# A change to a kernel

A Trainium2 kernel in raw Bass. Each change is traced through the code before it is run; then its result is given, and at the end why.

## The inputs

From the reference program:

~~~python
kernel_name = 'mk_cond_resid_d4_seqx_r8_6bd789'
~~~

The reference program's inputs, by name, type and shape:

~~~text
x: float32 [8, 128, 512]
itok_B_3_7: int32 [8]
pos_BxS: int32 [8, 128]
itok_B_0_7: int32 [8]
itok_B_0_23: int32 [8]
mask_BxS_bf1: bool [8, 128]
L0_cond_weight: float32 [8, 512, 512]
L1_cond_wq: float32 [512, 4096]
L1_cond_wk: float32 [512, 1024]
L1_cond_wv: float32 [512, 1024]
L1_cond_wo: float32 [4096, 512]
L1_cond_aq: float32 [8, 512, 16]
L1_cond_bq: float32 [8, 16, 4096]
L1_cond_ak: float32 [8, 512, 16]
L1_cond_bk: float32 [8, 16, 1024]
L1_cond_av: float32 [8, 512, 16]
L1_cond_bv: float32 [8, 16, 1024]
L1_cond_ao: float32 [8, 4096, 16]
L1_cond_bo: float32 [8, 16, 512]
L2_cond_A: float32 [8, 512, 16]
L2_cond_B: float32 [8, 16, 512]
L3_cond_W: float32 [512, 512]
L3_cond_b: float32 [512]
L3_cond_lora_As: float32 [32, 512, 16]
L3_cond_lora_Bs: float32 [32, 16, 512]
~~~

## The kernel

This version passes the check below. Parts that the changes do not touch are left out, as marked.

~~~python
from contextlib import ExitStack
import numpy as np
import concourse.bass as bass
from concourse import mybir
P = 128
F32 = mybir.dt.float32
F32R = mybir.dt.float32r
I32 = mybir.dt.int32
U8 = mybir.dt.uint8
ALU = mybir.AluOpType
ACT = mybir.ActivationFunctionType
NEG = -1.0e30
MAGIC = 1.5 * 2.0**23
TWO_PI = 2.0 * float(np.pi)
PI_A = 6.28125
PI_B = float(np.float32(np.floor((TWO_PI - PI_A) * 2.0**20) / 2.0**20))
PI_C = TWO_PI - PI_A - PI_B
PI_LIMIT = 3.1415925
THETA = 500000.0
HEAD_DIM = 128
R_PACK = 16
LORA_SCALE = 2.0
def program(nc, x, lora_ids, pos, attn_ids, slot_ids, mask, w0, wq, wk, wv, wo, aq, bq, ak, bk, av, bv, ao, bo,
            l2a, l2b, w3, b3, l3a, l3b, ident_c, causal_c, rope_c, gather_c, twin_c, out):
    B, T, HID = x.shape
    KC = HID // P
    D = P
    KVH = wk.shape[1] // D
    G = wq.shape[1] // wk.shape[1]
    R = aq.shape[2]
    NT = B * T
    assert R == R_PACK and KC * R * 2 == P
    HALF = B // 2
    HT = HALF * T
    PAIRS = B // 2
    GW = G * D
# ... lines 37 to 42 stand in the diff
    whole = ExitStack()
    with whole:
        def sb(ctx, name, shape, dt=F32):
            return ctx.enter_context(nc.sbuf_tensor(name, shape, dt))
        def ps(ctx, name, shape, dt=F32):
            return ctx.enter_context(nc.psum_tensor(name, shape, dt))
        def sem(ctx, name):
            return ctx.enter_context(nc.semaphore(name))
        def project(pe, bank, w_hi, w_lo, b_pack, ax, cols, half):
# ... lines 52 to 56 left out
            for pair in range(PAIRS // 2):
                n = half * PAIRS // 2 + pair
                last = pe.matmul(bank[:, pair * 2 * T:(pair + 1) * 2 * T], b_pack[:, n, cols],
                                 ax[:, n * 2 * T:(n + 1) * 2 * T], start=False, stop=(pair == PAIRS // 2 - 1))
            return last
# ... lines 62 to 76 stand in the diff
        l3a_in = sem(whole, "l3a_in")
        attn = ExitStack()
        attn.__enter__()
# ... lines 80 to 85 left out
        blk_hi = [sb(attn, "blk_hi0", [P, KC, GW], F32R)]
        blk_lo = [sb(attn, "blk_lo0", [P, KC, GW], F32R)]
        blk_b = [sb(attn, "blk_b0", [P, PAIRS, GW], F32R)]
        VB = KVH * D // GW
        UNITS = B
        assert VB * GW == KVH * D and GW // D * 2 == UNITS and KC + PAIRS == UNITS
        def load_block(dma, n, w_in, b_in):
            kind, j = ((1, n), (0, n - VB), (2, 0))[min(n // VB, 2)]
            cols = slice(j * GW, (j + 1) * GW)
            dma.dma_start(raw_w[:, :, :], (wk, wv, wq)[kind][:, cols].rearrange("(c p) n -> p c n", p=P)).then_inc(w_in, 16)
            src = (bq_sel if kind == 2 else bkv_sel[:, :, kind, :]).rearrange("(c two) r n -> two r c n", two=2)[:, :, :, cols]
            for quad in range(4):
# ... lines 98 to 107 stand in the diff
        with ExitStack() as c:
            w0_raw = [sb(c, f"w0_raw{i}", [P, KC, HID]) for i in range(2)]
            xt_hi = [sb(c, f"xt_hi{i}", [P, KC * T], F32R) for i in range(2)]
            xt_lo = [sb(c, f"xt_lo{i}", [P, KC * T], F32R) for i in range(2)]
            wt_hi = [sb(c, f"wt_hi{i}", [P, KC, HID], F32R) for i in range(2)]
            wt_lo = [sb(c, f"wt_lo{i}", [P, KC, HID], F32R) for i in range(2)]
            pos_i = sb(c, "pos_i", [P, NT], I32)
            ang = sb(c, "ang", [P, NT])
            turns = sb(c, "turns", [P, NT])
            rope_cols = sb(c, "rope_cols", [P, 3])
            mask_u8 = sb(c, "mask_u8", [P, NT], U8)
            causal = sb(c, "causal", [P, T])
            a_raw = sb(c, "a_raw", [P, B, KC, 3, R])
            a_hi = [sb(c, f"a_hi{i}", [P, KC, 3, R], F32R) for i in range(2)]
            a_lo = [sb(c, f"a_lo{i}", [P, KC, 3, R], F32R) for i in range(2)]
            axn = [sb(c, f"axn{i}", [P, 3, 4, 2, R], F32R) for i in range(2)]
            ps_ring = [ps(c, f"ps_ring{i}", [P, HID]) for i in range(3)]
            ps_y = [ps(c, f"ps_y{i}", [P, HID]) for i in range(2)]
            ps_x1 = ps(c, "ps_x1", [P, KC, T])
            ps_a = ps(c, "ps_a", [P, 3, R])
            ps_at = ps(c, "ps_at", [P, 3, T])
            ids_in = sem(c, "ids_in")
            consts_in = sem(c, "consts_in")
# ... lines 131 to 137 stand in the diff
            raw_b_in = sem(c, "raw_b_in")
            raw_hi_done = sem(c, "raw_hi_done")
            raw_lo_done = sem(c, "raw_lo_done")
# ... lines 141 to 152 left out
            ax_ready = sem(c, "ax_ready")
# ... lines 154 to 157 left out
            sines = sem(c, "sines")
            TILES = 1 + KC
            with nc.Block() as block:
                @block.sync
                def _(sp):
                    for n, ids in enumerate((lora_ids, attn_ids, slot_ids)):
                        sp.dma_start(id_rows[:, n, :], ids.rearrange("(a b) -> a b", a=1)).then_inc(ids_in, 16)
# ... lines 165 to 167 left out
                    for b in range(B):
                        a = sp.value_load(id_rows[0:1, 0, b:b + 1], min_val=0, max_val=w0.shape[0] - 1)
                        if b >= 2:
                            sp.wait_ge(tile_ready, TILES * (b - 1))
                        sp.dma_start(w0_raw[b % 2][:, :, :],
# ... lines 173 to 178 stand in the diff
                @block.gpsimd
                def _(pool):
                    pool.dma_start(pos_i[:, :], pos.rearrange("b t -> (b t)").partition_broadcast(P)).then_inc(tables_in, 16)
                    pool.dma_start(mask_u8[:, :], mask.rearrange("b t -> (b t)").partition_broadcast(P)).then_inc(tables_in, 16)
# ... lines 183 to 194 stand in the diff
                        a = pool.value_load(id_rows[0:1, 1, b:b + 1], min_val=0, max_val=bq.shape[0] - 1)
                        pick = bass.DynSlice(a, 1)
                        pool.dma_start(bq_sel[b:b + 1], bq[pick]).then_inc(gathered, 16)
                        pool.dma_start(ao_sel[b:b + 1], ao[pick]).then_inc(gathered, 16)
                    pool.wait_ge(tables_in, 64)
                    pool.wait_ge(gathered, 2 * B * 16)
                @block.tensor
                def _(pe):
                    def transposes(b):
# ... lines 204 to 206 left out
                        for j in range(TILES):
# ... lines 208 to 212 left out
                            for n in range(KC):
                                src = res[:, b, n * P:(n + 1) * P] if j == 0 else w0_raw[b % 2][:, n, (j - 1) * P:j * P]
                                mm = pe.matmul(ps_ring[m % 3][:, n * P:(n + 1) * P], src, ident[:, :], start=True, stop=True)
                            mm.then_inc(tile_ready, 1)
                    def product(b):
# ... lines 218 to 221 left out
                        for k in range(KC):
                            pe.wait_ge(tile_lo_done, TILES * b + k + 2)
                            row = slice(k * T, (k + 1) * T)
                            pe.matmul(ps_y[i][:, :], xt_hi[i][:, row], wt_hi[i][:, k, :], start=(k == 0), stop=False)
                            pe.matmul(ps_y[i][:, :], xt_hi[i][:, row], wt_lo[i][:, k, :], start=False, stop=False)
                            mm = pe.matmul(ps_y[i][:, :], xt_lo[i][:, row], wt_hi[i][:, k, :], start=False, stop=(k == KC - 1))
                        mm.then_inc(y_ready, 1)
                    def turn_x1(b):
# ... lines 230 to 232 left out
                        for k in range(KC):
                            mm = pe.matmul(ps_x1[:, k, :], res[:, b, k * P:(k + 1) * P], ident[:, :], start=True, stop=True)
                        mm.then_inc(x1t_ready, 1)
                    def adapters(b):
# ... lines 237 to 242 left out
                        for k in range(KC):
                            pe.matmul(ps_a[:, :, :], x1t_hi[:, k, cols], a_hi[i][:, k, :, :], start=(k == 0), stop=False)
                            pe.matmul(ps_a[:, :, :], x1t_hi[:, k, cols], a_lo[i][:, k, :, :], start=False, stop=False)
                            mm = pe.matmul(ps_a[:, :, :], x1t_lo[:, k, cols], a_hi[i][:, k, :, :], start=False, stop=(k == KC - 1))
                        mm.then_inc(ax_ready, 1)
                    def turn_ax(b):
# ... lines 249 to 253 left out
                        for n in range(3):
                            mm = pe.matmul(ps_at[:, n, :], axn[b % 2][:, n, :, :, :].rearrange("p a b r -> p (a b r)"),
# ... lines 256 to 270 left out
                def _(act):
# ... lines 272 to 279 left out
                                           ACT.Copy).then_inc(tile_hi_done, 1)
                    def split_x1(b):
# ... lines 282 to 292 stand in the diff
                        cols = slice(b * T, (b + 1) * T)
                        for n, dst in enumerate((axt[0], axt[1], axt_v)):
# ... lines 295 to 298 left out
                    for b in range(B + 3):
# ... lines 300 to 302 left out
                            split_x1(b - 1)
                        if 1 <= b <= B:
# ... lines 305 to 320 stand in the diff
                @block.vector
                def _(dve):
                    def split(b):
                        i = b % 2
                        for j in range(TILES):
# ... lines 326 to 328 left out
                            dve.tensor_tensor(lo, ps_ring[m % 3][:, :], hi.bitcast(F32), ALU.subtract).then_inc(tile_lo_done, 1)
                    def add(b):
                        dve.wait_ge(y_ready, b + 1)
                        dve.tensor_tensor(res[:, b, :], ps_y[b % 2][:, :], res[:, b, :], ALU.add).then_inc(x1_done, 1)
                    def split_x1(b):
                        dve.wait_ge(x1t_hi_done, b + 1)
                        cols = slice(b * T, (b + 1) * T)
                        dve.tensor_tensor(x1t_lo[:, :, cols], ps_x1[:, :, :], x1t_hi[:, :, cols].bitcast(F32),
                                          ALU.subtract).then_inc(x1t_lo_done, 1)
                    def split_a(b):
                        dve.wait_ge(a_hi_done, b + 1)
                        dve.tensor_tensor(a_lo[b % 2][:, :, :, :], a_raw[:, b, :, :, :], a_hi[b % 2][:, :, :, :].bitcast(F32),
                                          ALU.subtract).then_inc(a_lo_done, 1)
                    def pack_ax(b):
                        i = b % 2
                        dve.wait_ge(zeroed, i + 1)
                        dve.wait_ge(ax_ready, b + 1)
                        if b >= 2:
                            dve.wait_ge(axt_ready, b - 1)
                        for quad in (0, 2):
                            dve.tensor_copy(axn[i][:, :, quad, i, :], ps_a[:, :, :]).then_inc(axn_done, 1)
                        dve.wait_ge(axn_done, 4 * b + 2)
                        for quad in (1, 3):
                            dve.tensor_tensor(axn[i][:, :, quad, i, :], ps_a[:, :, :],
                                              axn[i][:, :, 0, i, :].bitcast(F32), ALU.subtract).then_inc(axn_done, 1)
                    steps = [0]
                    def step(instruction):
# ... lines 356 to 374 stand in the diff
                        step(dve.tensor_scalar(sin_t[:, :], sin_t[:, :], rope_cols[:, 2:3], None, ALU.mult))
                    def mask_table():
                        mb = maskbias[:, :, :].rearrange("p b t -> p (b t)")
# ... lines 378 to 383 stand in the diff
                    for b in range(B + 3):
# ... lines 385 to 415 stand in the diff
            blk_b.append(sb(c, "blk_b1", [P, PAIRS, GW], F32R))
            v_hi = [sb(c, f"v_hi{i}", [P, GW], F32R) for i in range(2)]
# ... lines 418 to 424 left out
            raw_hi_done = sem(c, "raw_hi_done2")
            raw_lo_done = sem(c, "raw_lo_done2")
# ... lines 427 to 435 left out
            with nc.Block() as block:
# ... lines 437 to 478 left out
                def _(dve):
                    low = slice(P // 2, P)
                    for n in range(BLOCKS * UNITS):
                        blk, u = divmod(n, UNITS)
                        if n < VU:
                            dve.wait_ge(v_hi_done, n + 1)
                            dve.tensor_tensor(v_lo[n % 2][:, :], ps_p[n % 4][:, :], v_hi[n % 2][:, :].bitcast(F32),
                                              ALU.subtract).then_inc(v_lo_done, 1)
                        else:
# ... lines 488 to 492 left out
                            dve.tensor_tensor(k_cos[half][:, :], ps_p[n % 4][:, :], cos_t[:, tok], ALU.mult).then_inc(k_mult, 1)
                            for to, at in ((0, 64), (64, 0)):
                                dve.tensor_tensor(k_sin[half][to:to + 64, :], ps_p[n % 4][at:at + 64, :], sin_t[to:to + 64, tok],
                                                  ALU.mult).then_inc(k_mult, 1)
                        i = (blk + 1) % 2
                        dve.wait_ge(raw_hi_done, n + 1)
                        if u < KC:
                            dve.tensor_tensor(blk_lo[i][:, u, :], raw_w[:, u, :], blk_hi[i][:, u, :].bitcast(F32),
                                              ALU.subtract).then_inc(raw_lo_done, 1)
                        else:
                            p = u - KC
                            dve.tensor_tensor(blk_b[i][low, p, :], raw_b[low, p, :], blk_b[i][low, p, :].bitcast(F32),
# ... lines 505 to 510 stand in the diff
                        if m >= 2:
                            pool.wait_ge(k_out[i], 16 * (m // 2))
                        pool.tensor_tensor(kr[i][:, :], k_cos[i][:, :], k_sin[i][:, :], ALU.add).then_inc(k_done, 1)
                @block.tensor
                def _(pe):
                    for n in range(BLOCKS * UNITS):
                        blk, u = divmod(n, UNITS)
                        i = blk % 2
                        if u == 0 and blk >= 1:
                            pe.wait_ge(raw_lo_done, UNITS * blk)
# ... lines 521 to 536 left out
        with ExitStack() as c:
# ... lines 538 to 542 left out
            ao_pack = sb(c, "ao_pack", [P, B, G, 2, R], F32R)
# ... lines 544 to 557 left out
            ot_hi = sb(c, "ot_hi", [P, G * T], F32R)
            ot_lo = sb(c, "ot_lo", [P, G * T], F32R)
# ... lines 560 to 564 left out
            ps_ao = ps(c, "ps_ao", [P, 512])
# ... lines 566 to 593 left out
            out_ready = sem(c, "out_ready")
            res_done = sem(c, "res_done")
            axo_done = sem(c, "axo_done")
# ... lines 597 to 601 left out
            with nc.Block() as block:
                @block.sync
                def _(sp):
# ... lines 605 to 655 left out
                    slots(KVH - 2, False, False)
                    sp.wait_ge(wq_lo_done, G * (KVH - 1))
                    sp.dma_start(raw_w[:, :, :], w3.rearrange("(c p) i -> p c i", p=P)).then_inc(w3_in, 16)
# ... lines 659 to 667 stand in the diff
                        sp.dma_start(l2a_sel[:, :, b, :], l2a[bass.DynSlice(a, 1)].rearrange("a (c p) r -> p (a c) r", p=P)).then_inc(l2_in, 16)
                    for b in range(B):
                        a = sp.value_load(id_rows[0:1, 2, b:b + 1], min_val=0, max_val=l3a.shape[0] - 1)
                        sp.dma_start(l3a_sel[:, :, b, :], l3a[bass.DynSlice(a, 1)].rearrange("a (c p) r -> p (a c) r", p=P)).then_inc(l3a_in, 16)
                @block.scalar
                def _(act):
                    def wq_hi_part(g, h):
                        act.wait_ge(wq_in, 16 * g)
                        cols = slice(h * D, (h + 1) * D)
                        act.activation(wq_hi[:, :, cols], wq_raw[:, :, cols], ACT.Copy).then_inc(wq_hi_done, 1)
# ... lines 678 to 680 left out
                    def wo_hi_part(g):
# ... lines 682 to 685 left out
                        act.activation(ao_pack[:, :, :, 0, :], ao_raw[:, :, :, :], ACT.Copy).then_inc(ao_hi_done, 1)
# ... lines 687 to 691 left out
                    def ot(t, i):
                        act.wait_ge(o_ready, t + 1)
                        if i is None or i >= 1:
                            act.wait_ge(out_ready, t)
# ... lines 696 to 752 left out
                def _(dve):
                    def rotate(n, half):
# ... lines 755 to 759 left out
                        for to, at in ((0, 64), (64, 0)):
                            dve.tensor_tensor(qs[to:to + 64, :], ps_q[at:at + 64, :], sin_t[to:to + 64, tok],
                                              ALU.mult).then_inc(q_mult, 1)
                    def bq_lo_part(n, p):
                        dve.wait_ge(bq_hi_done, n)
                        lo = slice(P // 2, P)
                        dve.tensor_tensor(bq_pack[lo, p, :], bq_raw[lo, p, :], bq_pack[lo, p, :].bitcast(F32),
                                           ALU.subtract).then_inc(bq_lo_done, 1)
                    def wo_lo_part(g):
                        for h in range(G):
                            dve.wait_ge(wo_hi_done, G * g + h + 1)
                            dve.tensor_tensor(wo_lo[:, h, :], wo_raw[:, h, :], wo_hi[:, h, :].bitcast(F32), ALU.subtract).then_inc(wo_lo_done, 1)
                        dve.wait_ge(ao_hi_done, g + 1)
                        dve.tensor_tensor(ao_pack[:, :, :, 1, :], ao_raw[:, :, :, :], ao_pack[:, :, :, 0, :].bitcast(F32),
                                          ALU.subtract).then_inc(ao_lo_done, 1)
                    def pt(t):
                        dve.wait_ge(pt_hi_done, t + 1)
                        dve.tensor_tensor(pt_lo[:, :], ps_t[:, :], pt_hi[:, :].bitcast(F32), ALU.subtract).then_inc(pt_lo_done, 1)
                    def ot(t):
                        dve.wait_ge(ot_hi_done, t + 1)
                        dve.tensor_tensor(ot_lo[:, :], ps_o[:, :], ot_hi[:, :].bitcast(F32), ALU.subtract).then_inc(ot_lo_done, 1)
# ... lines 781 to 790 stand in the diff
                            i = b % 2
                            dve.wait_ge(s_ready, t + 1)
                            if not first or b >= 1:
                                dve.wait_ge(exp_done, t)
                            dve.memset(gate[:, :], 0.0)
                            for h in range(G):
                                m = dve.tensor_tensor_reduce(out=sm[:, h, :], in0=ps_s[:, h, :], in1=maskbias[:, b, :], scale=-1.0,
                                                             scalar=3.0e38, op0=ALU.add, op1=ALU.min, accum_out=nmax[i][:, h:h + 1])
# ... lines 799 to 827 left out
                def _(pe):
# ... lines 829 to 835 left out
                    def scores(t, g, b):
# ... lines 837 to 841 left out
                        at = (b % HALF) * T
                        for h in range(G):
                            mm = pe.matmul(ps_s[:, h, :], qt[:, half, h, at:at + T], kt[:, b * T:(b + 1) * T], start=True, stop=True)
                        mm.then_inc(s_ready, 1)
                    def turn(t, b):
# ... lines 847 to 849 left out
                        for h in range(G):
                            mm = pe.matmul(ps_t[:, h * T:(h + 1) * T], prob[b % 2][:, h, :], ident[:, :], start=True, stop=True)
                        mm.then_inc(t_ready, 1)
# ... lines 853 to 860 left out
                    def outputs(t, g, b):
# ... lines 862 to 866 left out
                        for h in range(G):
                            q = slice(h * T, (h + 1) * T)
# ... lines 869 to 878 stand in the diff
                            scores(t, g, b)
                            if b < HALF:
                                queries(t + G, 1, b, None if first else (G * g, PAIRS * g))
                            elif not last:
                                queries(t + G, 0, b - HALF, (G * g + b - HALF + 1, PAIRS * g + 2))
                            if not first or b >= 1:
# ... lines 885 to 898 left out
        with ExitStack() as c:
            bo_pack = sb(c, "bo_pack", [P, PAIRS, HID], F32R)
            axo_pack = sb(c, "axo_pack", [P, B, T], F32R)
            w3t_hi = sb(c, "w3t_hi", [P, KC, HID], F32R)
            w3t_lo = sb(c, "w3t_lo", [P, KC, HID], F32R)
            l2b_hi = sb(c, "l2b_hi", [P, KC, PAIRS, 4, 2 * R], F32R)
            l2b_lo = sb(c, "l2b_lo", [P, KC, PAIRS, 4, 2 * R], F32R)
            l3a_hi = sb(c, "l3a_hi", [P, KC, PAIRS, 4, 2 * R], F32R)
            l3a_lo = sb(c, "l3a_lo", [P, KC, PAIRS, 4, 2 * R], F32R)
# ... lines 908 to 914 stand in the diff
            m_pack = sb(c, "m_pack", [P, PAIRS, 4, 2 * R], F32R)
            l3b_raw = sb(c, "l3b_raw", [P, PAIRS, HID])
            l3b_pack = sb(c, "l3b_pack", [P, PAIRS, HID], F32R)
            bias3 = sb(c, "bias3", [P, HID])
# ... lines 919 to 925 left out
            ps_h = [ps(c, f"ps_h{i}", [P, 512]) for i in range(2)]
            l3b_in = sem(c, "l3b_in")
# ... lines 928 to 939 left out
            bo_lo_done = sem(c, "bo_lo_done")
            wide_ready = sem(c, "wide_ready")
# ... lines 942 to 948 stand in the diff
            m_lo_done = sem(c, "m_lo_done")
            l3b_hi_done = sem(c, "l3b_hi_done")
# ... lines 951 to 957 left out
            L2B, X2 = KC, KC + 1
            CW = B
# ... lines 960 to 978 stand in the diff
                    sp.wait_ge(y_out, 16 * B)
                @block.tensor
                def _(pe):
                    def turn(n, tiles):
                        if n >= 3:
                            pe.wait_ge(turn_lo_done, n - 2)
                        for k, tile in enumerate(tiles):
                            mm = pe.matmul(ps_turn[n % 3][:, k * P:(k + 1) * P], tile, ident[:, :], start=True, stop=True)
                        mm.then_inc(turn_ready, 1)
# ... lines 988 to 991 left out
                    def narrow(n, hi, lo):
                        o = ps_h[n % 2][:, 0:2 * T]
                        pair = n % PAIRS
                        both = slice(2 * pair, 2 * pair + 2)
                        pe.wait_ge(turn_lo_done, X2 + 2 * pair + 2)
                        if n >= 2:
                            pe.wait_ge(own_done, n - 1)
                        for k in range(KC):
# ... lines 1000 to 1003 left out
                            mm = pe.matmul(o, w_lo, x2t_hi[:, both, k, :], start=False, stop=(k == KC - 1 and n < PAIRS))
# ... lines 1005 to 1016 left out
                    pe.wait_ge(l3a_in, 16 * B)
                    for k in range(KC):
                        mm = pe.matmul(ps_h[0][:, 0:P], l2a_sel[:, k, :, :].rearrange("p b r -> p (b r)"),
                                       l3a_sel[:, k, :, :].rearrange("p b r -> p (b r)"), start=(k == 0), stop=(k == KC - 1))
                    mm.then_inc(m_ready, 1)
# ... lines 1022 to 1028 left out
                    for k in range(KC):
                        mm = pe.matmul(o[:, k * P:(k + 1) * P], l2a_sel[:, k, :, :].rearrange("p b r -> p (b r)"), ident[:, :],
                                       start=False, stop=(k == KC - 1))
                    mm.then_inc(wide_ready, 1)
# ... lines 1033 to 1039 stand in the diff
                    pe.wait_ge(l3a_lo_done, 4)
                    pe.wait_ge(m_lo_done, 1)
                    for pair in range(PAIRS):
                        o, mm = narrow(PAIRS + pair, l3a_hi, l3a_lo)
                        pe.wait_ge(h_lo_done, 2 * pair + 2)
                        pe.matmul(o, m_pack[:, pair, :, :].rearrange("p q r -> p (q r)"), h2_pack[:, 2 * pair:2 * pair + 2, :],
# ... lines 1046 to 1058 left out
                def _(act):
                    def tile(n):
                        act.wait_ge(turn_ready, n + 1)
                        return ps_turn[n % 3]
                    def pack_hi(n, pack):
# ... lines 1064 to 1070 stand in the diff
                        act.activation(axo_pack[:, i:B:2, :], ps_h[i][:, :].rearrange("p (b t) -> p b t", t=T), ACT.Copy).then_inc(axo_hi_done, 1)
                    for k in range(KC):
                        act.activation(w3t_hi[:, k, :], tile(k)[:, :], ACT.Copy).then_inc(turn_hi_done, 1)
                    bank = tile(L2B)[:, :].rearrange("p (k c r) -> p k c r", k=KC, c=PAIRS)
                    for quad in range(4):
                        act.activation(l2b_hi[:, :, :, quad, :], bank, ACT.Copy).then_inc(turn_hi_done, 1)
                    act.activation(l2a_hi[:, :, :], l2a_sel[:, :, :, :].rearrange("p k b r -> p k (b r)"), ACT.Copy).then_inc(l2a_hi_done, 1)
                    for b in range(B):
                        act.activation(x2t_hi[:, b, :, :].rearrange("p c n -> p (c n)"), tile(X2 + b)[:, :], ACT.Copy).then_inc(turn_hi_done, 1)
                        if b == 0:
                            act.wait_ge(l3a_in, 16 * B)
                        if b < 4:
                            act.activation(l3a_hi[:, :, :, b, :], l3a_sel[:, :, :, :].rearrange("p k (c two) r -> p k c (two r)", two=2),
                                           ACT.Copy).then_inc(l3a_hi_done, 1)
# ... lines 1085 to 1097 stand in the diff
                @block.vector
                def _(dve):
                    low = slice(P // 2, P)
# ... lines 1101 to 1103 left out
                    def add(n, dst):
                        dve.wait_ge(wide_ready, n + 1)
                        dve.tensor_tensor(dst, ps_wide[n % 3][:, :], dst, ALU.add).then_inc(wide_done, 1)
                    def own_columns(n, scale):
# ... lines 1108 to 1111 left out
                        dve.scalar_tensor_tensor(own[n % 2][:, :, :], ps_h[n % 2][:, 0:2 * T].rearrange("p (a t) -> p a t", t=T), scale,
                                                 twin[:, :].unsqueeze(2).broadcast_to([P, 2, T]), ALU.mult, ALU.mult).then_inc(own_done, 1)
# ... lines 1114 to 1121 left out
                    for i in range(2):
                        dve.wait_ge(axo_hi_done, i + 1)
                        for at in (32, 96):
                            dve.tensor_tensor(axo_pack[at:at + 32, i:B:2, :], ps_h[i][at:at + 32, :].rearrange("p (b t) -> p b t", t=T),
                                              axo_pack[at:at + 32, i:B:2, :].bitcast(F32), ALU.subtract).then_inc(axo_lo_done, 1)
                    for k in range(KC):
                        tile(k)
                        dve.tensor_tensor(w3t_lo[:, k, :], ps_turn[k % 3][:, :], w3t_hi[:, k, :].bitcast(F32), ALU.subtract).then_inc(turn_lo_done, 1)
                        if k == 1:
                            dve.wait_ge(bo_hi_done, 1)
                            low_half(bo_pack, raw_b).then_inc(bo_lo_done, 1)
                    for b in range(B):
                        add(b, res[:, b, :])
                    dve.wait_ge(l2a_hi_done, 1)
                    dve.tensor_tensor(l2a_lo[:, :, :], l2a_sel[:, :, :, :].rearrange("p k b r -> p k (b r)"), l2a_hi[:, :, :].bitcast(F32),
                                      ALU.subtract).then_inc(l2a_lo_done, 1)
                    bank = tile(L2B)[:, :].rearrange("p (k c r) -> p k c r", k=KC, c=PAIRS)
                    for quad in range(4):
# ... lines 1140 to 1146 stand in the diff
                        tile(X2 + b)
                        dve.tensor_tensor(x2t_lo[:, b, :, :].rearrange("p c n -> p (c n)"), ps_turn[(X2 + b) % 3][:, :],
                                          x2t_hi[:, b, :, :].rearrange("p c n -> p (c n)").bitcast(F32), ALU.subtract).then_inc(turn_lo_done, 1)
                    for pair in range(PAIRS):
                        own_columns(pair, 1.0)
                        pack_lo(pair, h2_pack)
                        if pair == 0:
# ... lines 1154 to 1158 left out
                    low_half(c_pack, c_raw).then_inc(c_lo_done, 1)
# ... lines 1160 to 1163 left out
                    low_half(l3b_pack, l3b_raw).then_inc(l3b_lo_done, 1)
# ... lines 1165 to 1168 left out
                def _(pool):
                    for quad in range(4):
                        pool.wait_ge(l3a_hi_done, quad + 1)
                        pool.tensor_tensor(l3a_lo[:, :, :, quad, :], l3a_sel[:, :, :, :].rearrange("p k (c two) r -> p k c (two r)", two=2),
                                           l3a_hi[:, :, :, quad, :].bitcast(F32), ALU.subtract).then_inc(l3a_lo_done, 1)
                    pool.wait_ge(bias_in, 16)
                    for b in range(B):
                        pool.wait_ge(turn_ready, X2 + b + 1)
                        pool.tensor_tensor(res[:, b, :], res[:, b, :], bias3[:, :], ALU.add).then_inc(bias_done, 1)
# ... lines 1178 to 1181 left out
def constants():
    half = HEAD_DIM // 2
    freq = np.float32(THETA) ** (-np.arange(half, dtype=np.float32) / np.float32(half))
    root = float(HEAD_DIM) ** -0.25
    rope = np.zeros((P, 3), np.float32)
    rope[:, 0] = np.concatenate([freq, freq])
    rope[:, 1] = root
# ... lines 1189 to 1195 stand in the diff
def kernel(**inputs):
    import concourse.bacc as bacc
# ... lines 1198 to 1200 left out
    for name, a in [(n, inputs[n]) for n in _INS] + list(constants().items()):
        a = np.ascontiguousarray(a)
# ... lines 1203 to 1210 left out
~~~

## The check

Each version is built for the chip and then run in the instruction-level simulator with its race detector on. The run must end, and the outputs must be finite and agree with the reference within bounds. A version can fail by a data race, a semaphore race, a deadlock, NaN or inf, wrong values, a read of memory that it has not written, or a refusal by the build. The simulator fills memory that was never written with NaN and refuses most reads of bytes that still belong to an earlier tile.

## Change 1, to the kernel above

~~~diff
--- before.py
+++ after.py
@@ -37,6 +37,10 @@
     bq_sel = nc.dram_tensor("bq_sel", (B, R, KVH * GW), F32, kind="Internal").ap()
     bkv_sel = nc.dram_tensor("bkv_sel", (B, R, 2, KVH * D), F32, kind="Internal").ap()
     ao_sel = nc.dram_tensor("ao_sel", (B, KVH * GW, R), F32, kind="Internal").ap()
+    bo_sel = nc.dram_tensor("bo_sel", (B, R, HID), F32, kind="Internal").ap()
+    l3b_sel = nc.dram_tensor("l3b_sel", (B, R, HID), F32, kind="Internal").ap()
+    c_rows = nc.dram_tensor("c_rows", (B, R, HID), F32, kind="Internal").ap()
+    m_rows = nc.dram_tensor("m_rows", (B, R, 2 * R), F32, kind="Internal").ap()
     k_rot = nc.dram_tensor("k_rot", (KVH, D, NT), F32, kind="Internal").ap()
     v_hi_d = nc.dram_tensor("v_hi_d", (KVH, T, B, D), F32, kind="Internal").ap()
     v_lo_d = nc.dram_tensor("v_lo_d", (KVH, T, B, D), F32, kind="Internal").ap()
@@ -62,15 +66,16 @@
         res = sb(whole, "res", [P, B, HID])
         ident = sb(whole, "ident", [P, P])
         ident_r = sb(whole, "ident_r", [P, P], F32R)
-        axo = sb(whole, "axo", [P, B, T])
+        axo = sb(whole, "axo", [2 * R, B, T])
         id_rows = sb(whole, "id_rows", [1, 3, B], I32)
         raw_w = sb(whole, "raw_w", [P, KC, GW])
         raw_b = sb(whole, "raw_b", [P, PAIRS, GW])
-        row_gather = sb(whole, "row_gather", [P, 2, P])
+        row_gather = sb(whole, "row_gather", [2 * R, 2, P])
         twin = sb(whole, "twin", [P, 2])
         l2b_sel = sb(whole, "l2b_sel", [P, HID])
         l2a_sel = sb(whole, "l2a_sel", [P, KC, B, R])
         l3a_sel = sb(whole, "l3a_sel", [P, KC, B, R])
+        last_gathered = sem(whole, "last_gathered")
         w3_in = sem(whole, "w3_in")
         bo_in = sem(whole, "bo_in")
         l2_in = sem(whole, "l2_in")
@@ -98,10 +103,9 @@
                 for two in range(2):
                     at = 32 * quad + two * R
                     dma.dma_start(raw_b[at:at + R, :, :], src[two]).then_inc(b_in, 16)
-        def load_rows(dma, pack, b, src, a, done):
+        def load_rows(dma, pack, src, done):
             for quad in range(4):
-                at = 32 * quad + b % 2 * R
-                dma.dma_start(pack[at:at + R, b // 2, :], src[bass.DynSlice(a, 1)].rearrange("a r n -> (a r) n")).then_inc(done, 16)
+                dma.dma_start(pack[32 * quad:32 * quad + 32, :, :], src.rearrange("(c two) r n -> (two r) c n", two=2)).then_inc(done, 16)
         mid = ExitStack()
         mid.__enter__()
         axt_v = sb(mid, "axt_v", [P, NT], F32R)
@@ -131,7 +135,7 @@
             tables_in = sem(c, "tables_in")
             x_in = [sem(c, f"x_in{b}") for b in range(B)]
             w0_in = [sem(c, f"w0_in{i}") for i in range(2)]
-            a_in = sem(c, "a_in")
+            a_in = [sem(c, f"a_in{b}") for b in range(B)]
             gathered_kv = sem(c, "gathered_kv")
             gathered = sem(c, "gathered")
             raw_w_in = sem(c, "raw_w_in")
@@ -173,6 +177,10 @@
                                      w0[bass.DynSlice(a, 1), :, :].rearrange("a (c p) i -> p (a c) i", p=P)).then_inc(w0_in[b % 2], 16)
                         if b + 1 < B:
                             sp.dma_start(res[:, b + 1, :], x[b + 1]).then_inc(x_in[b + 1], 16)
+                        pick = sp.value_load(id_rows[0:1, 1, b:b + 1], min_val=0, max_val=aq.shape[0] - 1)
+                        for n, src in enumerate((aq, ak, av)):
+                            sp.dma_start(a_raw[:, b, :, n, :],
+                                         src[bass.DynSlice(pick, 1)].rearrange("a (c p) r -> p (a c) r", p=P)).then_inc(a_in[b], 16)
                         if b == 4:
                             sp.wait_ge(gathered_kv, 2 * B * 16)
                             load_block(sp, 0, raw_w_in, raw_b_in)
@@ -183,12 +191,9 @@
                     pool.dma_start(causal[:, :], causal_c).then_inc(tables_in, 16)
                     pool.dma_start(rope_cols[:, :], rope_c).then_inc(tables_in, 16)
                     pool.wait_ge(ids_in, 48)
-                    picks = []
                     for b in range(B):
                         a = pool.value_load(id_rows[0:1, 1, b:b + 1], min_val=0, max_val=bq.shape[0] - 1)
                         pick = bass.DynSlice(a, 1)
-                        for n, src in enumerate((aq, ak, av)):
-                            pool.dma_start(a_raw[:, b, :, n, :], src[pick].rearrange("a (c p) r -> p (a c) r", p=P)).then_inc(a_in, 16)
                         pool.dma_start(bkv_sel[b:b + 1, :, 0, :], bk[pick]).then_inc(gathered_kv, 16)
                         pool.dma_start(bkv_sel[b:b + 1, :, 1, :], bv[pick]).then_inc(gathered_kv, 16)
                     for b in range(B):
@@ -282,11 +287,9 @@
                         act.wait_ge(x1t_ready, b + 1)
                         act.activation(x1t_hi[:, :, b * T:(b + 1) * T], ps_x1[:, :, :], ACT.Copy).then_inc(x1t_hi_done, 1)
                     def split_a(b):
-                        if b == 0:
-                            act.wait_ge(a_in, 48 * B)
-                        else:
-                            if b >= 2:
-                                act.wait_ge(ax_ready, b - 1)
+                        act.wait_ge(a_in[b], 48)
+                        if b >= 2:
+                            act.wait_ge(ax_ready, b - 1)
                         act.activation(a_hi[b % 2][:, :, :, :], a_raw[:, b, :, :, :], ACT.Copy).then_inc(a_hi_done, 1)
                     def copy_axt(b):
                         act.wait_ge(axt_ready, b + 1)
@@ -305,16 +308,17 @@
                             split_a(b - 1)
                         if b >= 3:
                             copy_axt(b - 3)
-                        if b == 3:
+                        if b == 2:
                             act.wait_ge(tab, 7)
                             act.activation(sin_t[:, :], ang[:, :], ACT.Sin).then_inc(sines, 1)
                         if b == 5:
                             act.wait_ge(tab, 15)
                             act.activation(cos_t[:, :], ang[:, :], ACT.Sin).then_inc(sines, 1)
-                        if b == 6:
                             act.wait_ge(raw_w_in, 16)
-                            for k in range(KC):
+                        if b in (5, 6):
+                            for k in range(2 * (b - 5), 2 * (b - 5) + 2):
                                 act.activation(blk_hi[0][:, k, :], raw_w[:, k, :], ACT.Copy).then_inc(raw_hi_done, 1)
+                        if b == 7:
                             act.wait_ge(raw_b_in, 128)
                             for p in range(PAIRS):
                                 act.activation(blk_b[0][:, p, :], raw_b[:, p, :], ACT.Copy).then_inc(raw_hi_done, 1)
@@ -356,19 +360,23 @@
                         steps[0] += 1
                         instruction.then_inc(tab, 1)
                         dve.wait_ge(tab, steps[0])
-                    def angles(quarter):
-                        if quarter:
-                            dve.wait_ge(sines, 1)
+                    def angles(quarter, part):
+                        if part == 0:
+                            if quarter:
+                                dve.wait_ge(sines, 1)
+                            else:
+                                dve.wait_ge(tables_in, 64)
+                            step(dve.tensor_scalar(ang[:, :], pos_i[:, :], rope_cols[:, 0:1], None, ALU.mult))
+                            step(dve.tensor_scalar(turns[:, :], ang[:, :], 1.0 / TWO_PI, quarter, ALU.mult, ALU.add))
+                            step(dve.tensor_scalar(turns[:, :], turns[:, :], MAGIC, -MAGIC, ALU.add, ALU.add))
+                        elif part == 1:
+                            for share in (PI_A, PI_B):
+                                step(dve.scalar_tensor_tensor(ang[:, :], turns[:, :], -share, ang[:, :], ALU.mult, ALU.add))
                         else:
-                            dve.wait_ge(tables_in, 64)
-                        step(dve.tensor_scalar(ang[:, :], pos_i[:, :], rope_cols[:, 0:1], None, ALU.mult))
-                        step(dve.tensor_scalar(turns[:, :], ang[:, :], 1.0 / TWO_PI, quarter, ALU.mult, ALU.add))
-                        step(dve.tensor_scalar(turns[:, :], turns[:, :], MAGIC, -MAGIC, ALU.add, ALU.add))
-                        for part in (PI_A, PI_B, PI_C):
-                            step(dve.scalar_tensor_tensor(ang[:, :], turns[:, :], -part, ang[:, :], ALU.mult, ALU.add))
-                        if quarter:
-                            step(dve.tensor_scalar(ang[:, :], ang[:, :], TWO_PI / 4, None, ALU.add))
-                        step(dve.tensor_scalar(ang[:, :], ang[:, :], PI_LIMIT, -PI_LIMIT, ALU.min, ALU.max))
+                            step(dve.scalar_tensor_tensor(ang[:, :], turns[:, :], -PI_C, ang[:, :], ALU.mult, ALU.add))
+                            if quarter:
+                                step(dve.tensor_scalar(ang[:, :], ang[:, :], TWO_PI / 4, None, ALU.add))
+                            step(dve.tensor_scalar(ang[:, :], ang[:, :], PI_LIMIT, -PI_LIMIT, ALU.min, ALU.max))
                     def scale_tables():
                         dve.wait_ge(sines, 2)
                         step(dve.tensor_scalar(cos_t[:, :], cos_t[:, :], rope_cols[:, 1:2], None, ALU.mult))
@@ -378,6 +386,28 @@
                         step(dve.tensor_scalar(mb, mask_u8[:, :], -NEG, NEG, ALU.mult, ALU.add))
                         for b in range(B):
                             step(dve.tensor_tensor(maskbias[:, b, :], maskbias[:, b, :], causal[:, :], ALU.min))
+                    def block_lo(first, last):
+                        low = slice(P // 2, P)
+                        for u in range(first, last):
+                            dve.wait_ge(raw_hi_done, u + 1)
+                            if u < KC:
+                                dve.tensor_tensor(blk_lo[0][:, u, :], raw_w[:, u, :], blk_hi[0][:, u, :].bitcast(F32),
+                                                  ALU.subtract).then_inc(raw_lo_done, 1)
+                            else:
+                                p = u - KC
+                                dve.tensor_tensor(blk_b[0][low, p, :], raw_b[low, p, :], blk_b[0][low, p, :].bitcast(F32),
+                                                  ALU.subtract).then_inc(raw_lo_done, 1)
+                    def tables(b):
+                        if b < 3:
+                            angles(0.0, b)
+                        elif b < 6:
+                            angles(0.25, b - 3)
+                        elif b == 6:
+                            mask_table()
+                            block_lo(0, 2)
+                        elif b == 7:
+                            block_lo(2, 4)
+                            scale_tables()
                     for i in range(2):
                         dve.memset(axn[i][:, :, :, :, :].bitcast(F32), 0.0).then_inc(zeroed, 1)
                     split(0)
@@ -385,31 +415,15 @@
                         if b + 1 < B:
                             split(b + 1)
                         if b < B:
+                            tables(b)
                             add(b)
                         if 1 <= b <= B:
                             split_x1(b - 1)
                             split_a(b - 1)
                         if 2 <= b <= B + 1:
                             pack_ax(b - 2)
-                        if b == 2:
-                            angles(0.0)
-                        if b == 4:
-                            angles(0.25)
-                            assert steps[0] == 15
-                        if b == 5:
-                            mask_table()
-                        if b == 6:
-                            scale_tables()
-                        if b == 7:
-                            for k in range(KC):
-                                dve.wait_ge(raw_hi_done, k + 1)
-                                dve.tensor_tensor(blk_lo[0][:, k, :], raw_w[:, k, :], blk_hi[0][:, k, :].bitcast(F32),
-                                                  ALU.subtract).then_inc(raw_lo_done, 1)
-                            low = slice(P // 2, P)
-                            for p in range(PAIRS):
-                                dve.wait_ge(raw_hi_done, KC + p + 1)
-                                dve.tensor_tensor(blk_b[0][low, p, :], raw_b[low, p, :], blk_b[0][low, p, :].bitcast(F32),
-                                                  ALU.subtract).then_inc(raw_lo_done, 1)
+                        if b == B:
+                            block_lo(KC, UNITS)
         with ExitStack() as c:
             blk_hi.append(sb(c, "blk_hi1", [P, KC, GW], F32R))
             blk_lo.append(sb(c, "blk_lo1", [P, KC, GW], F32R))
@@ -505,6 +519,11 @@
                                               ALU.subtract).then_inc(raw_lo_done, 1)
                 @block.gpsimd
                 def _(pool):
+                    for b in range(B):
+                        a = pool.value_load(id_rows[0:1, 1, b:b + 1], min_val=0, max_val=bo.shape[0] - 1)
+                        pool.dma_start(bo_sel[b:b + 1], bo[bass.DynSlice(a, 1)]).then_inc(last_gathered, 16)
+                        a = pool.value_load(id_rows[0:1, 2, b:b + 1], min_val=0, max_val=l3b.shape[0] - 1)
+                        pool.dma_start(l3b_sel[b:b + 1], l3b[bass.DynSlice(a, 1)]).then_inc(last_gathered, 16)
                     for m in range(VU):
                         i = m % 2
                         pool.wait_ge(k_mult, 3 * m + 3)
@@ -659,9 +678,8 @@
                     sp.dma_start(row_gather[:, :, :], gather_c).then_inc(w3_in, 16)
                     sp.dma_start(twin[:, :], twin_c).then_inc(w3_in, 16)
                     sp.wait_ge(bq_lo_done, PAIRS * (KVH - 1))
-                    for b in range(B):
-                        a = sp.value_load(id_rows[0:1, 1, b:b + 1], min_val=0, max_val=bo.shape[0] - 1)
-                        load_rows(sp, raw_b, b, bo, a, bo_in)
+                    sp.wait_ge(last_gathered, 2 * B * 16)
+                    load_rows(sp, raw_b, bo_sel, bo_in)
                     for b in range(B):
                         a = sp.value_load(id_rows[0:1, 0, b:b + 1], min_val=0, max_val=l2a.shape[0] - 1)
                         sp.dma_start(l2b_sel[b * R:(b + 1) * R, :], l2b[bass.DynSlice(a, 1)].rearrange("a r n -> (a r) n")).then_inc(l2_in, 16)
@@ -781,10 +799,7 @@
                     def add(t, b):
                         dve.wait_ge(out_ready, t + 1)
                         dve.tensor_tensor(res[:, b, :], ps_out[:, :], res[:, b, :], ALU.add).then_inc(res_done, 1)
-                        for h in range(G):
-                            rows = slice(2 * R * h, 2 * R * (h + 1))
-                            dve.tensor_tensor(axo[rows, b, :], ps_ao[rows, h * T:(h + 1) * T], axo[rows, b, :],
-                                              ALU.add).then_inc(axo_done, 1)
+                        dve.tensor_tensor(axo[:, b, :], ps_ao[0:2 * R, 0:T], axo[:, b, :], ALU.add).then_inc(axo_done, 1)
                     def slots(g, first, last):
                         for b in range(B):
                             t = B * g + b
@@ -869,10 +884,13 @@
                             pe.matmul(ps_out[:, :], ot_hi[:, q], wo_hi[:, h, :], start=(h == 0), stop=False)
                             pe.matmul(ps_out[:, :], ot_hi[:, q], wo_lo[:, h, :], start=False, stop=False)
                             pe.matmul(ps_out[:, :], ot_lo[:, q], wo_hi[:, h, :], start=False, stop=(h == G - 1))
-                        pe.wait_ge(axo_done, G * t + 1)
-                        w = ao_pack[:, b, :, :, :].rearrange("p h a r -> p (h a r)")
-                        pe.matmul(ps_ao[:, :], w, ot_hi[:, :], start=True, stop=False)
-                        pe.matmul(ps_ao[:, :], w, ot_lo[:, :], start=False, stop=True).then_inc(out_ready, 1)
+                        pe.wait_ge(axo_done, t + 1)
+                        for h in range(G):
+                            q = slice(h * T, (h + 1) * T)
+                            w = ao_pack[:, b, h, :, :].rearrange("p a r -> p (a r)")
+                            pe.matmul(ps_ao[0:2 * R, 0:T], w, ot_hi[:, q], start=(h == 0), stop=False)
+                            mm = pe.matmul(ps_ao[0:2 * R, 0:T], w, ot_lo[:, q], start=False, stop=(h == G - 1))
+                        mm.then_inc(out_ready, 1)
                     def slots(g, first, last):
                         for b in range(B):
                             t = B * g + b
@@ -908,7 +926,7 @@
             l2a_hi = sb(c, "l2a_hi", [P, KC, B * R], F32R)
             l2a_lo = sb(c, "l2a_lo", [P, KC, B * R], F32R)
             cm = sb(c, "cm", [P, HID])
-            mm_sb = sb(c, "mm_sb", [P, B * R])
+            mm_sb = sb(c, "mm_sb", [P, 2 * R])
             c_raw = sb(c, "c_raw", [P, PAIRS, HID])
             c_pack = sb(c, "c_pack", [P, PAIRS, HID], F32R)
             m_raw = sb(c, "m_raw", [P, PAIRS, 2 * R])
@@ -942,7 +960,10 @@
             wide_done = sem(c, "wide_done")
             m_ready = sem(c, "m_ready")
             m_done = sem(c, "m_done")
-            cm_in = sem(c, "cm_in")
+            m_out = sem(c, "m_out")
+            m_in = sem(c, "m_in")
+            c_out = sem(c, "c_out")
+            c_in = sem(c, "c_in")
             c_hi_done = sem(c, "c_hi_done")
             c_lo_done = sem(c, "c_lo_done")
             m_hi_done = sem(c, "m_hi_done")
@@ -960,19 +981,16 @@
             with nc.Block() as block:
                 @block.sync
                 def _(sp):
-                    for b in range(B):
-                        a = sp.value_load(id_rows[0:1, 2, b:b + 1], min_val=0, max_val=l3b.shape[0] - 1)
-                        load_rows(sp, l3b_raw, b, l3b, a, l3b_in)
+                    load_rows(sp, l3b_raw, l3b_sel, l3b_in)
                     sp.dma_start(bias3[:, :], b3.partition_broadcast(P)).then_inc(bias_in, 16)
-                    sp.wait_ge(m_done, 1)
-                    for quad in range(4):
-                        for n in range(PAIRS):
-                            rows = slice(2 * R * n, 2 * R * (n + 1))
-                            sp.dma_start(m_raw[32 * quad:32 * quad + 32, n, :], mm_sb[rows, rows]).then_inc(cm_in, 16)
+                    sp.wait_ge(m_done, PAIRS)
+                    sp.dma_start(m_rows.rearrange("b r n -> (b r) n"), mm_sb[:, :]).then_inc(m_out, 16)
+                    sp.wait_ge(m_out, 16)
+                    load_rows(sp, m_raw, m_rows, m_in)
                     sp.wait_ge(wide_done, CW + 1)
-                    for quad in range(4):
-                        for n in range(PAIRS):
-                            sp.dma_start(c_raw[32 * quad:32 * quad + 32, n, :], cm[2 * R * n:2 * R * (n + 1), :]).then_inc(cm_in, 16)
+                    sp.dma_start(c_rows.rearrange("b r n -> (b r) n"), cm[:, :]).then_inc(c_out, 16)
+                    sp.wait_ge(c_out, 16)
+                    load_rows(sp, c_raw, c_rows, c_in)
                     for b in range(B):
                         sp.wait_ge(wide_done, CW + 1 + b + 1)
                         sp.dma_start(out[b], res[:, b, :]).then_inc(y_out, 16)
@@ -1033,7 +1051,7 @@
                     for b in range(B):
                         pe.wait_ge(wide_done, b + 1)
                         turn(X2 + b, [res[:, b, k * P:(k + 1) * P] for k in range(KC)])
-                    pe.wait_ge(m_done, 1)
+                    pe.wait_ge(m_done, PAIRS)
                     for pair in range(PAIRS):
                         o, mm = narrow(pair, l2b_hi, l2b_lo)
                         mm.then_inc(h_ready, 1)
@@ -1064,7 +1082,7 @@
                         pair = n % PAIRS
                         act.wait_ge(own_done, n + 1)
                         act.activation(pack[:, 2 * pair:2 * pair + 2, :], own[n % 2][:, :, :], ACT.Copy).then_inc(h_hi_done, 1)
-                    act.wait_ge(bo_in, 64 * B)
+                    act.wait_ge(bo_in, 64)
                     act.activation(bo_pack[:, :, :], raw_b[:, :, :], ACT.Copy).then_inc(bo_hi_done, 1)
                     for i in range(2):
                         act.wait_ge(axo_ready, i + 1)
@@ -1085,13 +1103,14 @@
                     for pair in range(PAIRS):
                         pack_hi(pair, h2_pack)
                         if pair == 0:
-                            act.wait_ge(cm_in, 16 * 4 * PAIRS * 2)
+                            act.wait_ge(m_in, 64)
                             for quad in range(4):
                                 act.activation(m_pack[:, :, quad, :], m_raw[:, :, :], ACT.Copy).then_inc(m_hi_done, 1)
                         if pair == 1:
+                            act.wait_ge(c_in, 64)
                             act.activation(c_pack[:, :, :], c_raw[:, :, :], ACT.Copy).then_inc(c_hi_done, 1)
                         if pair == 2:
-                            act.wait_ge(l3b_in, 64 * B)
+                            act.wait_ge(l3b_in, 64)
                             act.activation(l3b_pack[:, :, :], l3b_raw[:, :, :], ACT.Copy).then_inc(l3b_hi_done, 1)
                     for pair in range(PAIRS):
                         pack_hi(PAIRS + pair, h3_pack)
@@ -1140,7 +1159,9 @@
                         lo = dve.tensor_tensor(l2b_lo[:, :, :, quad, :], bank, l2b_hi[:, :, :, quad, :].bitcast(F32), ALU.subtract)
                     lo.then_inc(turn_lo_done, 1)
                     dve.wait_ge(m_ready, 1)
-                    dve.tensor_copy(mm_sb[:, :], ps_h[0][:, 0:P]).then_inc(m_done, 1)
+                    for pair in range(PAIRS):
+                        rows = slice(2 * R * pair, 2 * R * (pair + 1))
+                        dve.tensor_copy(mm_sb[rows, :], ps_h[0][rows, rows]).then_inc(m_done, 1)
                     dve.wait_ge(wide_ready, CW + 1)
                     dve.tensor_copy(cm[:, :], ps_wide[CW % 3][:, :]).then_inc(wide_done, 1)
                     for b in range(B):
@@ -1189,7 +1210,7 @@
     rope[:half, 2] = -root
     rope[half:, 2] = root
     causal = np.where(np.tril(np.ones((P, P), bool)), 0.0, NEG).astype(np.float32)
-    row, col = np.arange(P)[:, None], np.arange(P)[None, :]
+    row, col = np.arange(2 * R_PACK)[:, None], np.arange(P)[None, :]
     twin = np.stack([(np.arange(P) // R_PACK) % 2 == i for i in range(2)], 1).astype(np.float32)
     gather = np.stack([(row % R_PACK == col % R_PACK) & (col // R_PACK % 2 == i) for i in range(2)], 1).astype(np.float32)
     return {"ident_c": np.eye(P, dtype=np.float32), "causal_c": causal, "rope_c": rope, "gather_c": gather, "twin_c": twin}
~~~

### Trace

1. Hunks in order.
 - DRAM scratch `bo_sel`, `l3b_sel`, `c_rows`, `m_rows` added.
 - `axo` and `row_gather` cut to 32 partitions; semaphore `last_gathered` added.
 - `load_rows` becomes four DMAs of 32 partitions each.
 - `a_in` becomes a list; the `a_raw` loads move from gpsimd to sync.
 - Scalar: `split_a` waits per b; Sin at b==2; `blk_hi` spread over b 5 and 6; `blk_b` at 7.
 - Vector: `angles` cut into parts; `tables`, `block_lo` added and placed before `add(b)`.
 - Second block: gpsimd gathers into `bo_sel`, `l3b_sel`.
 - Third: one `load_rows` of `bo_sel`; `add` and `outputs` use `ps_ao[0:2 * R, 0:T]`.
 - Fourth: `mm_sb` [128, 32], new semaphores `m_out/m_in/c_out/c_in`, DRAM bounces, `m_done` target PAIRS.
 - `gather` constant gets 32 rows.

2. Shapes. `KC * R * 2 == P` with R=16 gives KC=4, HID=512. `UNITS = B`, `KC + PAIRS == UNITS` and PAIRS=B/2 give B=8, PAIRS=4; `GW // D * 2 == UNITS` gives G=4, GW=512. The matmul of `ident` operands into `ps_x1 [P, KC, T]` makes T 128.

3. `load_rows`. Source (8,16,512) is viewed as "(two r) c n": two steps 16·512, r steps 512, so they merge into one step of 512 with count 32; c steps 2·16·512. Destination is `pack[32q:32q+32, :, :]`, 32×4×512, partitions in dim 0 only. Row two·16+r, slot c receives b=2c+two, which is what the removed `at = 32 * quad + b % 2 * R` with slot `b // 2` gave. Four DMAs give 64, matching `bo_in, 64` and `l3b_in, 64`. Legal and equal.

4. Who fills `bo_sel` and `l3b_sel`? gpsimd in the second block, 16 DMAs, so 256 on `last_gathered`; row 1 of `id_rows` picks `bo`, row 2 picks `l3b`, as the removed lines did. SP runs `sp.wait_ge(last_gathered, 2 * B * 16)` = 256 before the first read, and its fourth-block read of `l3b_sel` follows that same wait on SP. The full total means that every DMA has landed. gpsimd already waited `ids_in, 48` in the first block. The old `bq_lo_done` wait still guards the overwrite of `raw_b`. Closed.

5. Adapter loads. SP at b issues three DMAs, 48 on `a_in[b]`; ACT waits `a_in[b]` at 48, the full count, with nobody else incrementing it. DVE reads `a_raw[:, b]` after `a_hi_done, b + 1`, behind the ACT wait. `a_hi[b % 2]` at b=2 is rewritten after `ax_ready, 1`, and the products of b=0 that raise it read both halves. SP reads row 1 of `id_rows`: the SP wait on `ids_in` stands in lines 165 to 167, left out; its exact value is not visible.

6. Table steps. Part 0: 3 steps; part 1: 2; part 2 with quarter 0.0: 2, total 7. Quarter 0.25: 3+2+3=8, total 15. ACT waits 7 and 15. Part 0 of the second set waits `sines, 1`, so `ang` is not rewritten under the Sin. Every `step` waits on its own increment, so same-engine reads are ordered. `mask_table` does not touch `ang`. `scale_tables` waits `sines, 2`.

7. Can the earlier Sin deadlock? ACT at b=2 waits tab 7, which DVE reaches in its iteration 2 after `split(3)`. `split(3)` needs the ACT high halves of b=3. If ACT makes tiles of b+1 in iteration b, they are issued before the wait. If it makes only tiles of b, ACT stands at b=2 and DVE waits for b=3: a cycle. The same question arises at b=5, where tab 15 comes after DVE's `split(6)`. The deciding lines 295 to 302 are left out. The old placement (ACT b==3 waiting on DVE's b==2) fits both readings, so it settles nothing. DVE itself primes with `split(0)` and runs `split(b + 1)`; the four hidden lines before the loop leave room for the same priming on ACT. This stays an open risk.

8. Taking the b+1 form, the rest of the cross waits: ACT b=2 also needs `add(1)`, DVE iteration 1, done before. ACT b=5 needs `add(4)` and `pack_ax(2)`, both DVE iterations up to 4. DVE `tables(3)` needs ACT's b=2 Sin, which needs only tab 7. `raw_w_in, 16` at ACT b=5 comes from SP b=4, which waits `tile_ready` 15 (tiles of b 0 to 2) and `gathered_kv` 256; gpsimd reaches the latter with no wait on compute. No cycle there.

9. `block_lo`. DVE b=6 handles u 0,1: `raw_hi_done` 1,2 from ACT b=5. DVE b=7 handles 2,3: ACT b=6, which needs `add(5)` and `pack_ax(3)`, both behind DVE. DVE b=8 handles 4..7: ACT b=7 after `raw_b_in, 128` (eight DMAs). ACT b=7 needs `add(6)` and `pack_ax(4)` from DVE b=6. All eight units are split once, in order, before the block ends. Closed.

10. `outputs`. For each h the stationary slice is [P, 2·16=32], moving T columns, output 32 partitions at start 0, one quadrant, one bank. `start=(h == 0)` only on the first hi product, and the other seven accumulate. Formerly the diagonal blocks h were kept in rows 32h; now they are summed over h in PSUM, rows a·16+r. The other group goes to `ps_out`, another tensor, so does its clear hit this group? Its matmuls come before this group and in another tensor. The add gives one `axo_done` per t. The old target `G * t + 1` implies one initial increment, so `t + 1` means adds 0..t-1 are finished. At t=0 it needs 1; at t=9 it needs 10. DVE's add follows `out_ready, t + 1` on the last matmul. `axo[:, b, :]` of the previous g is ordered through that chain. The initial clear of `axo` is in lines left out.

11. `gather` is now (32,1) against (1,128), stacked to (32,2,128), matching `row_gather [2 * R, 2, P]`. Summing rows r and 16+r restores hi plus lo; the head sum is already made. `twin` builds its own arange and is unchanged. The products that contract `row_gather` with `axo` are left out; both tensors have 32 partitions, so full slices agree.

12. `mm_sb`. DVE copies `ps_h[0][rows, rows]`, starts 0,32,64,96, 32×32 fp32, into the same partitions: legal. Four increments, and PE and SP wait for PAIRS=4, so `narrow(0)` reuses `ps_h[0]` only after all the reads. `m_rows` viewed "(b r) n" is 128×32; `m_raw[two·16+r, c, n]` becomes mm[32c+two·16+r, 32c+n], the old block. `c_rows` carries `cm` likewise.

13. DRAM bounce ordering: the Trainium skill's DMA page says two DMAs on one queue are not ordered and only the full semaphore count is. SP waits `m_out, 16` and `c_out, 16` between write and read. ACT waits `m_in, 64` and `c_in, 64`. `wide_done` CW+1=9 counts eight adds and the `cm` copy, neither of which follows an ACT wait on `c_in`; no cycle.

14. Weighing. Data movement, counts and layouts all close. The one exposed point is step 7, whose deciding lines are hidden. The riskiest new access is PE's rewrite of `ps_ao[0:2 * R, 0:T]` against DVE's read, closed by `pe.wait_ge(axo_done, t + 1)`. The forecast is a pass, with a deadlock as the leading alternative.

Verdict before the run: it passes the check (chance of passing: 84 in 100).

### Result

The version passed the check.

## Why change 1 passed

A near version produced NaN or inf:

~~~text
NonfiniteError: bo_sel has 65536 nan elements, 100%
~~~

From that version to this one:

~~~diff
--- before.py
+++ after.py
@@ -76,4 +76,5 @@
         l2a_sel = sb(whole, "l2a_sel", [P, KC, B, R])
         l3a_sel = sb(whole, "l3a_sel", [P, KC, B, R])
+        last_gathered = sem(whole, "last_gathered")
         w3_in = sem(whole, "w3_in")
         bo_in = sem(whole, "bo_in")
@@ -519,4 +520,9 @@
                 @block.gpsimd
                 def _(pool):
+                    for b in range(B):
+                        a = pool.value_load(id_rows[0:1, 1, b:b + 1], min_val=0, max_val=bo.shape[0] - 1)
+                        pool.dma_start(bo_sel[b:b + 1], bo[bass.DynSlice(a, 1)]).then_inc(last_gathered, 16)
+                        a = pool.value_load(id_rows[0:1, 2, b:b + 1], min_val=0, max_val=l3b.shape[0] - 1)
+                        pool.dma_start(l3b_sel[b:b + 1], l3b[bass.DynSlice(a, 1)]).then_inc(last_gathered, 16)
                     for m in range(VU):
                         i = m % 2
@@ -673,5 +679,13 @@
                     sp.dma_start(twin[:, :], twin_c).then_inc(w3_in, 16)
                     sp.wait_ge(bq_lo_done, PAIRS * (KVH - 1))
+                    sp.wait_ge(last_gathered, 2 * B * 16)
                     load_rows(sp, raw_b, bo_sel, bo_in)
+                    for b in range(B):
+                        a = sp.value_load(id_rows[0:1, 0, b:b + 1], min_val=0, max_val=l2a.shape[0] - 1)
+                        sp.dma_start(l2b_sel[b * R:(b + 1) * R, :], l2b[bass.DynSlice(a, 1)].rearrange("a r n -> (a r) n")).then_inc(l2_in, 16)
+                        sp.dma_start(l2a_sel[:, :, b, :], l2a[bass.DynSlice(a, 1)].rearrange("a (c p) r -> p (a c) r", p=P)).then_inc(l2_in, 16)
+                    for b in range(B):
+                        a = sp.value_load(id_rows[0:1, 2, b:b + 1], min_val=0, max_val=l3a.shape[0] - 1)
+                        sp.dma_start(l3a_sel[:, :, b, :], l3a[bass.DynSlice(a, 1)].rearrange("a (c p) r -> p (a c) r", p=P)).then_inc(l3a_in, 16)
                 @block.scalar
                 def _(act):
~~~

The easiest place to break was the new DRAM staging: `load_rows(sp, raw_b, bo_sel, bo_in)` reads a scratch tensor that only another engine fills. In the passing version gpsimd issues one `bo_sel[b:b + 1]` and one `l3b_sel[b:b + 1]` DMA for each of 8 values of b. Those 16 DMAs raise `last_gathered` to 256, and SP runs `sp.wait_ge(last_gathered, 2 * B * 16)` before its first read.

The near version lacks the semaphore, the gathers and the wait. `bo_sel` has 8 × 16 × 512 = 65536 elements, exactly the count in the message, so the whole tensor was unwritten and still held the NaN fill. It also lacks the `l2b_sel`, `l2a_sel` and `l3a_sel` loads, but the message names only `bo_sel`. Without the gathers `l3b_sel` would be unwritten as well; the message does not reach it.

The deciding rule comes from the check and its message: scratch must be written before it is read. That the full count proves the data landed comes from the Trainium skill's DMA page, which says that only the completion semaphore orders dependent DMAs. Removing the wait alone is not run.

On a chip. No chip run of this version is shown, and a pass in the simulator leaves that open.

The trace in hindsight. The forecast was right. Step 4 decided it: 16 gathers, 256 on `last_gathered`, and SP's wait ahead of both reads. Step 7 rested on left-out lines about how far ACT splits ahead; the pass settles that no deadlock occurs in the simulator, at b=2 or at b=5. Step 5 left the value of SP's `ids_in` wait open, and step 10 left the initial `axo` clear and its increment unseen; the race-free, correct run closes both for the simulator. Step 14 named the `ps_ao` rewrite as the riskiest access, while the near version's failure lay in the `bo_sel` staging that step 4 had closed.

To carry over. When a direct load is replaced by staging through an internal DRAM tensor, find the DMAs that write every slice of it and what orders the reading queue's first read behind their full count, here SP's `sp.wait_ge(last_gathered, 2 * B * 16)`.
